# A change to a kernel

A Trainium2 kernel in raw Bass. Each change is traced through the code before it is run; then its result is given, and at the end why.

## The inputs

From the reference program:

~~~python
kernel_name = 'mk_decoder_postln_d1_seqx_r4_ef8fb2'
~~~

The reference program's inputs, by name, type and shape:

~~~text
x: float32 [16, 256, 256]
ctx_1024: float32 [16, 77, 256]
L0_attn_in_w: float32 [512, 256]
L0_attn_in_b: float32 [512]
L0_attn_conv_w: float32 [512, 1, 4]
L0_attn_conv_b: float32 [512]
L0_attn_xp_w: float32 [32, 512]
L0_attn_xp_b: float32 [32]
L0_attn_out_w: float32 [256, 16]
L0_attn_out_b: float32 [256]
L0_xattn_gamma_media: float32 [256]
L0_xattn_beta_media: float32 [256]
L0_xattn_gamma_lat: float32 [256]
L0_xattn_beta_lat: float32 [256]
L0_xattn_Wq: float32 [256, 1024]
L0_xattn_bq: float32 [1024]
L0_xattn_Wkv: float32 [256, 2048]
L0_xattn_bkv: float32 [2048]
L0_xattn_Wo: float32 [1024, 256]
L0_xattn_bo: float32 [256]
L0_ffn_expert_embeddings: float32 [8, 256]
L0_ffn_first_linear: float32 [8, 512, 256]
L0_ffn_second_linear: float32 [8, 256, 512]
~~~

## The kernel

This version passes the check below. Parts that the changes do not touch are left out, as marked.

~~~python
from contextlib import ExitStack
import numpy as np
import concourse.bass as bass
from concourse import mybir
F32 = mybir.dt.float32
F32R = mybir.dt.float32r
U32 = mybir.dt.uint32
ALU = mybir.AluOpType
ACT = mybir.ActivationFunctionType
AX = mybir.AxisListType
P = 128
B, S, D = 16, 256, 256
# ... lines 13 to 16 left out
E, I = 8, 512
NTOK = B * S
CAP = NTOK // E
EPS = 1e-5
KD = D // P
NT = S // P
# ... lines 23 to 25 left out
KT = 3
KROWS = [P, P, CTX]
ROW = D + 4
ST = CAP // P
QSCALE = float(DH) ** -0.5
S0, T0, AVB, WOB, G0, NG = 0, 2, 3, 4, 5, 3
V_INB, V_CW, V_CB, V_BQ, V_BK, V_BV = 0, 4, 20, 24, 32, 40
V_GM, V_BM, V_GL, V_BL, V_N = 48, 50, 52, 54, 56
UNITS = [
# ... lines 35 to 46 left out
def need(eng, sem, value):
    if isinstance(value, int) and value <= 0:
        return
    eng.wait_ge(sem, value)
def at(b, value):
    return isinstance(b, int) and b == value
def build(nc, x, xT, ctxt, in_w, xp_w, out_w, vecs, vec16, Wq, Wkv, Wo, bo, emb, W1, W2, out):
    slots = nc.dram_tensor("slots", (E * CAP + 4 * P, ROW), F32).ap()
    accd = nc.dram_tensor("accd", (NTOK + CAP, D), F32).ap()
    top = ExitStack()
    with top:
        def sb(name, shape, dt=F32, where=top):
            return where.enter_context(nc.sbuf_tensor(name, shape, dt))
        def sem(name):
            return top.enter_context(nc.semaphore(name))
        ps = top.enter_context(nc.psum_tensor("ps", [P, 8, 512], F32))
        ident = sb("ident", [P, P])
        powm = sb("powm", [P, 4])
# ... lines 65 to 93 left out
        trash = s1("trash", [P, NT, 2])
        tokf = s1("tokf", [P, NT])
# ... lines 96 to 142 left out
        xrow = s1("xrow", [P, NT, ROW])
# ... lines 144 to 146 left out
        idxf = s1("idxf", [P, NT, 2])
        mask = s1("mask", [P, NT, 2, E])
        dd = s1("dd", [P, NT])
        w2u = s1("w2u", [P, NT])
        den = s1("den", [P, NT])
        wgt = s1("wgt", [P, NT, 2])
        gate = s1("gate", [P, NT])
        tot = s1("tot", [P, NT, E])
        seen = s1("seen", [P, NT, E])
        prod = s1("prod", [P, NT * 2, E])
        rank = s1("rank", [P, NT, 2])
        keep = s1("keep", [P, NT, 2])
        slot_a = s1("slot_a", [P, NT, 2])
        slot_b = s1("slot_b", [P, NT, 2])
        slot_u = s1("slot_u", [P, NT * 2], U32)
        one.close()
# ... lines 163 to 173 stand in the diff
        h_hi = s2("h_hi", [P, I // P, CAP], F32R)
        h_lo = s2("h_lo", [P, I // P, CAP], F32R)
        yo = [s2(f"yo{i}", [P, ST, D]) for i in range(2)]
        ef = s2("ef", [P, 1])
        wa = s2("wa", [P, ST])
# ... lines 179 to 192 stand in the diff
        xT_ld, x_ld, ctx_ld = sem("xT_ld"), sem("x_ld"), sem("ctx_ld")
        const_set, initr_set, init_st, zero_set = sem("const_set"), sem("initr_set"), sem("init_st"), sem("zero_set")
        w_hi_set, w_lo_set, xpw_set = sem("w_hi_set"), sem("w_lo_set"), sem("xpw_set")
        bvb_set, cvec_mm, cvec_set = sem("bvb_set"), sem("cvec_mm"), sem("cvec_set")
        passed, bq_set = sem("passed"), sem("bq_set")
        s_mm, nmx_set, exp_set, rinv_set, norm_set = (
            sem("s_mm"), sem("nmx_set"), sem("exp_set"), sem("rinv_set"), sem("norm_set"))
        t_mm, pTh_set, pTl_set, av_mm, oTh_set, oTl_set, wo_mm = (
            sem("t_mm"), sem("pTh_set"), sem("pTl_set"), sem("av_mm"), sem("oTh_set"), sem("oTl_set"), sem("wo_mm"))
        k_mm, kh_set, kl_set = sem("k_mm"), sem("kh_set"), sem("kl_set")
        q_mm, qh_set, ql_set = sem("q_mm"), sem("qh_set"), sem("ql_set")
        v_mm, vh_set, vl_set = sem("v_mm"), sem("vh_set"), sem("vl_set")
        in_mm, hp_set, tap_set, cv_set, th_set, h2_set = (
            sem("in_mm"), sem("hp_set"), [sem(f"tap_set{i}") for i in range(NC)], sem("cv_set"), sem("th_set"), sem("h2_set"))
        xp_mm, e1_set, ut_set, th2_set, dec_set, gt_set, inp_set, ys_set = (
            sem("xp_mm"), sem("e1_set"), sem("ut_set"), sem("th2_set"), sem("dec_set"), sem("gt_set"),
            sem("inp_set"), sem("ys_set"))
        op_mm, xa_set, ast_set, amv_set, avv_set, ars_set = (
            sem("op_mm"), sem("xa_set"), sem("ast_set"), sem("amv_set"), sem("avv_set"), sem("ars_set"))
        lnp_set, x1p_set, x1_set, ln_mm, lnf_set = (
            sem("lnp_set"), sem("x1p_set"), sem("x1_set"), sem("ln_mm"), sem("lnf_set"))
        xst_set, xmv_set, xvv_set, xrs_set, cxn_set, ctx_mm, cxf_set = (
            sem("xst_set"), sem("xmv_set"), sem("xvv_set"), sem("xrs_set"), sem("cxn_set"), sem("ctx_mm"), sem("cxf_set"))
        kvh_set, kvl_set = sem("kvh_set"), sem("kvl_set")
        xb_set, cst_set, cmv_set, cvv_set, crs_set, x2_set, x2_st = (
            sem("xb_set"), sem("cst_set"), sem("cmv_set"), sem("cvv_set"), sem("crs_set"), sem("x2_set"), sem("x2_st"))
        x2T_mm, x2T_set, dots_mm, m8_set, i8_set, idx_set, mask_set, dd_set, w2u_set, den_set, w1_set = (
            sem("x2T_mm"), sem("x2T_set"), sem("dots_mm"), sem("m8_set"), sem("i8_set"), sem("idx_set"),
            sem("mask_set"), sem("dd_set"), sem("w2u_set"), sem("den_set"), sem("w1_set"))
# ... lines 222 to 227 stand in the diff
            sem("xt_mm"), sem("xth_set"), sem("xtl_set"), sem("h_mm"), sem("hh_set"), sem("hl_set"), sem("o_mm"), sem("yo_set"))
        ef_set, wab_set, wsl_set, tku_set, add_done = (
            sem("ef_set"), sem("wab_set"), sem("wsl_set"), sem("tku_set"), sem("add_done"))
        fx_ld, fst_set, fmv_set, fvv_set, frs_set, fnm_set, fy_set, out_st = (
            [sem(f"fx_ld{i}") for i in range(LC)], sem("fst_set"), sem("fmv_set"), sem("fvv_set"), sem("frs_set"),
            sem("fnm_set"), sem("fy_set"), sem("out_st"))
        def need_apart(eng, sem, value):
            need(eng, sem, value)
# ... lines 236 to 246 left out
        def units(slot, have):
            at = sum(len(u) for u in UNITS[:slot])
# ... lines 249 to 259 left out
        def bodies(eng, body):
            nxt, prv, att = {"nxt"}, {"prv"}, {"att"}
# ... lines 262 to 276 left out
        CHUNKS = [(wkv_v[k][:, 0:INNER], 1, k) for k in range(KD)]
# ... lines 278 to 288 left out
        def _(sp):
# ... lines 290 to 297 left out
            for c, (src, _, _) in enumerate(CHUNKS):
                dst = staged(c)
                if len(src.shape) == 3:
                    dst = dst.rearrange("p (h n) -> p h n", n=D)
                sp.dma_start(dst, src).then_inc(raw_ld[c], 16)
            sp.wait_ge(initr_set, 2)
            for e in range(E):
                sp.dma_start(slots[e * CAP:(e + 1) * CAP, :].rearrange("(s p) c -> p s c", p=P),
# ... lines 306 to 311 stand in the diff
                    need(sp, in_mm, 2 * a)
                    sp.dma_start(xts[:], xT_d[bass.ds(a, 1)].rearrange("o p k s -> (o p) k s")).then_inc(xT_ld, 16)
                    need(sp, cxn_set, a)
                    sp.dma_start(cxs[:], ctxt[bass.ds(a, 1)].rearrange("o p d -> (o p) d")).then_inc(ctx_ld, 16)
                    need(sp, xa_set, a)
                    sp.dma_start(xs[:], x_d[bass.ds(a, 1)].rearrange("o p t d -> (o p) t d")).then_inc(x_ld, 16)
                if at(b, 0):
                    sp.wait_ge(w_lo_set, len(CHUNKS))
# ... lines 320 to 361 stand in the diff
            def three(dst, hi1, lo1, hi2, lo2, first, last):
                pe.matmul(dst, hi1, lo2, start=first, stop=False, skip_group_check=True)
                pe.matmul(dst, lo1, hi2, start=False, stop=False, skip_group_check=True)
                return pe.matmul(dst, hi1, hi2, start=False, stop=last, skip_group_check=True)
            def scores(b, h):
# ... lines 367 to 371 left out
                for t in range(NT):
                    c = (h % 2) * S + t * P
                    last = three(ps[:, S0 + t, 0:KCOL], q_hi[:, h // 2 % 2, c:c + P], q_lo[:, h // 2 % 2, c:c + P],
# ... lines 375 to 406 left out
            def unit(name, idx, bb, par, g):
# ... lines 408 to 422 left out
                if name == "v":
                    j, half = idx % KT, idx // KT
# ... lines 425 to 532 left out
            def rows(e, u, loaded):
                need(pe, xsl_ld[u], loaded)
                need(pe, xtl_set, 2 * e)
                for k in range(KD):
                    for s in range(ST):
                        last = pe.transpose(ps[:, k, s * P:(s + 1) * P], xsl[u][:, s, k * P:(k + 1) * P], ident[:])
                    last.then_inc(xt_mm, 1)
            def inner(e, u):
                need(pe, xtl_set, 2 * e + 2)
                need(pe, wl_set, 2 * e + 2)
                for i in range(I // P):
                    need(pe, hl_set, 4 * e - 3 + i)
                    for k in range(KD):
                        c = slice(k * I + i * P, k * I + (i + 1) * P)
                        last = three(ps[:, 2 + i, :], w1_hi[u][:, c], w1_lo[u][:, c], xs_hi[:, k, :], xs_lo[:, k, :],
                                     k == 0, k == KD - 1)
                    last.then_inc(h_mm, 1)
            def outer(e, u):
                for pair in range(ST // 2):
                    need(pe, yo_set, 4 * e - 2 + 2 * pair)
                    for i in range(I // P):
                        if pair == 0:
                            need(pe, hl_set, 4 * e + i + 1)
                        for half in range(2):
                            s = 2 * pair + half
                            c = slice(i * D, (i + 1) * D)
                            last = three(ps[:, 6 + pair, half * D:(half + 1) * D], h_hi[:, i, s * P:(s + 1) * P],
# ... lines 560 to 572 stand in the diff
                outer(2 * i, 0)
            inner(E - 1, 1)
            outer(E - 1, 1)
        @block.scalar
        def _(act):
            IDN = ACT.Identity
            def unit(name, idx, bb, par, g):
                if name == "k":
# ... lines 581 to 583 left out
                    act.activation(k_hi[:, idx % 2, :], g[:, 0:KCOL], IDN,
                                   bias=vec[:, V_BK + idx:V_BK + idx + 1]).then_inc(kh_set, 1)
                if name == "q":
# ... lines 587 to 589 left out
                    for c in range(2):
                        h = 2 * idx + c
                        last = act.activation(q_hi[:, idx % 2, c * S:(c + 1) * S], g[:, c * S:(c + 1) * S], IDN,
                                              bias=vec[:, V_BQ + h:V_BQ + h + 1])
                    last.then_inc(qh_set, 1)
                if name == "v":
                    j, half = idx % KT, idx // KT
# ... lines 597 to 600 left out
                if name == "in":
                    need(act, in_mm, 2 * bb + idx + 1)
                    need(act, cv_set, 4 * bb - 2 + 2 * idx)
                    for c in range(2):
                        ct = 2 * idx + c
                        last = act.activation(hp[:, ct, TAPS - 1:], g[:, c * S:(c + 1) * S], IDN,
                                              bias=vec[:, V_INB + ct:V_INB + ct + 1])
# ... lines 608 to 610 left out
                    for c in range(2):
                        ct = 2 * idx + c
                        act.activation(cv[:, ct, :], hp[:, ct, 0:S], IDN, bias=vec[:, V_CB + ct:V_CB + ct + 1],
                                       scale=vec[:, V_CW + 4 * ct:V_CW + 4 * ct + 1]).then_inc(tap_set[ct], 1)
# ... lines 615 to 622 left out
                if name == "ctxT":
                    need(act, ctx_mm, bb + 1)
                    need(act, kvl_set, 3 * bb)
                    for k in range(KD):
                        last = act.activation(full[:, k, S:KEYS], g[:, k * 80:k * 80 + CTX], IDN,
                                              bias=vec[:, V_BM + k:V_BM + k + 1], scale=vec[:, V_GM + k:V_GM + k + 1])
                    last.then_inc(cxf_set, 1)
                if name == "ln":
                    need(act, ln_mm, bb + 1)
                    need(act, kvl_set, 3 * bb)
                    for k in range(KD):
                        act.activation(full[:, k, 0:S], g[:, k * S:(k + 1) * S], IDN,
                                       bias=vec[:, V_BL + k:V_BL + k + 1],
                                       scale=vec[:, V_GL + k:V_GL + k + 1]).then_inc(lnf_set, 1)
                if name == "x2T":
                    need(act, x2T_mm, bb + 1)
                    need(act, dots_mm, bb)
                    act.activation(x2T[:].rearrange("p k s -> p (k s)"), g, ACT.Copy).then_inc(x2T_set, 1)
                if name == "dots":
                    need(act, dd_set, bb + 1)
# ... lines 643 to 652 stand in the diff
                a = b + 1
                need(act, cv_set, 4 * a + 2 * u + 2)
                need(act, xp_mm, a)
                act.activation(th[:, 2 * u:2 * u + 2, :], cv[:, 2 * u:2 * u + 2, :], ACT.Tanh,
                               scale=0.5).then_inc(th_set, 1)
# ... lines 658 to 660 left out
            def body(b, par, have, had):
                for h in range(H):
                    n = 8 * b + h
                    here = "att" in have
                    prev = here if h else "prv" in have
                    prev2 = here if h > 1 else "prv" in have
                    if prev2:
                        need(act, av_mm, n - 1)
                        need(act, wo_mm, n - 3)
                        act.activation(oT_hi[:, h % 2, :], ps[:, AVB, 0:S], ACT.Copy).then_inc(oTh_set, 1)
                    if here:
                        need(act, nmx_set, n + 1)
                        need(act, t_mm, 2 * n - 2)
                        for t in range(NT):
                            act.activation(prob[:, h % 2, t, 0:KEYS], ps[:, S0 + t, 0:KEYS], ACT.Exp,
                                           bias=nmx[:, h % 2, t:t + 1],
# ... lines 677 to 693 left out
                    for c in SPLIT_AT[h] if at(b, -1) else ():
                        _, which, half = CHUNKS[c]
# ... lines 696 to 702 left out
            def xparts(e):
                for k in range(KD):
                    need(act, xt_mm, 2 * e + k + 1)
                    need(act, h_mm, 4 * e)
                    act.activation(xs_hi[:, k, :], ps[:, k, :], ACT.Copy).then_inc(xth_set, 1)
            def relu(e):
                for i in range(I // P):
                    need(act, h_mm, 4 * e + i + 1)
                    need(act, o_mm, 2 * e)
                    act.activation(h_hi[:, i, :], ps[:, 2 + i, :], ACT.Relu).then_inc(hh_set, 1)
            def result(e, u):
                need(act, wsl_set, e + 1)
                need(act, add_done, 64 * (e - 1))
                for s in range(ST):
                    if s % 2 == 0:
                        need(act, o_mm, 2 * e + s // 2 + 1)
                    act.activation(yo[u][:, s, :], ps[:, 6 + s // 2, (s % 2) * D:(s % 2 + 1) * D], ACT.Copy,
                                   scale=wsl[u][:, s:s + 1]).then_inc(yo_set, 1)
            xparts(0)
            parts(1, 1)
# ... lines 723 to 741 stand in the diff
            def minus(dst, src, hi):
                return dve.tensor_tensor(dst, src, ap(hi), ALU.subtract)
            def unit(name, idx, bb, par, g):
                if name == "k":
                    n = 8 * bb + idx
                    need(dve, kh_set, n + 1)
                    dve.scalar_tensor_tensor(out=k_lo[:, idx % 2, :], in0=g[:, 0:KCOL],
                                             scalar=vec[:, V_BK + idx:V_BK + idx + 1], in1=ap(k_hi[:, idx % 2, :]),
                                             op0=ALU.add, op1=ALU.subtract).then_inc(kl_set, 1)
# ... lines 751 to 759 left out
                if name == "v":
                    j, half = idx % KT, idx // KT
# ... lines 762 to 826 left out
            def silu(a, u):
                need(dve, th_set, 2 * a + u + 1)
                o = (slice(None), slice(2 * u, 2 * u + 2), slice(None))
                dve.scalar_tensor_tensor(out=th[o], in0=th[o], scalar=1.0, in1=cv[o], op0=ALU.add,
                                         op1=ALU.mult).then_inc(h2_set, 1)
            dve.wait_ge(vec_ld, 16)
            dve.tensor_scalar(vec[:, V_BQ:V_BQ + H], vec[:, V_BQ:V_BQ + H], QSCALE, None, ALU.mult).then_inc(bq_set, 1)
# ... lines 834 to 841 left out
            for i in range(2):
                for part in (kv_hi[i], kv_lo[i]):
                    last = dve.memset(ap(part[:, :, KEYS:KCOL]), 0.0)
            last.then_inc(zero_set, 1)
            dve.wait_ge(bq_set, 1)
# ... lines 847 to 852 stand in the diff
                minus(w2_lo[u][:], w2r, w2_hi[u][:]).then_inc(wl_set, 1)
            def context_stats(b, par):
                need(dve, ctx_ld, 16 * b + 32)
                dve.bn_stats(x_st[:], cxs[:]).then_inc(xst_set, 1)
                need_apart(dve, xst_set, b + 2)
                dve.bn_aggr(x_mv[:], x_st[:]).then_inc(xmv_set, 1)
                need(dve, xmv_set, b + 2)
                dve.tensor_scalar(x_vv[:], x_mv[:, 1:2], EPS, None, ALU.add).then_inc(xvv_set, 1)
# ... lines 861 to 864 left out
            def latents(b, par):
                need(dve, ars_set, b + 2)
                need(dve, ln_mm, b + 1)
                for t in range(NT):
                    dve.tensor_scalar(lnp[:, t, :], xa[:, t, :], a_mv[:, t, 0:1], a_rs[:, 1, t:t + 1],
                                      ALU.subtract, ALU.mult).then_inc(lnp_set, 1)
# ... lines 871 to 876 left out
            def residual(b, par):
                need(dve, wo_mm, 8 * b)
                need(dve, x1_set, b)
                dve.tensor_tensor(xb[:].rearrange("p t d -> p (t d)"), ps[:, WOB, :],
                                  x1[1 - par][:].rearrange("p t d -> p (t d)"), ALU.add).then_inc(xb_set, 1)
            def residual_stats(b, par):
                need(dve, xb_set, b)
                for t in range(NT):
                    dve.bn_stats(c_st[:, t, :], xb[:, t, :]).then_inc(cst_set, 1)
                for t in range(NT):
                    need_apart(dve, cst_set, 2 * b - 1 + t)
# ... lines 888 to 893 stand in the diff
                need(dve, den_set, b)
                dve.reciprocal(wgt[:, :, 0], den[:]).then_inc(w1_set, 1)
            def t_(ct, k):
                return "nxt", lambda b, par: tap(b + 1, ct, k)
            STEPS_AT = {
                (0, "A"): [("nxt", context_stats)],
                (0, "D"): [t_(0, 1), t_(1, 1)],
                (1, "A"): [t_(0, 2)],
                (1, "B"): [t_(1, 2)],
                (1, "C"): [t_(0, 3)],
                (1, "D"): [t_(1, 3), ("prv", residual)],
                (2, "A"): [t_(2, 1)],
                (2, "B"): [t_(3, 1)],
                (2, "C"): [("prv", residual_stats), ("nxt", lambda b, par: silu(b + 1, 0))],
                (2, "D"): [t_(2, 2)],
                (3, "A"): [t_(3, 2)],
                (3, "B"): [t_(2, 3)],
# ... lines 911 to 918 stand in the diff
                    if who in have:
                        step(b, par)
            def body(b, par, have, had):
                for h in range(H):
                    n = 8 * b + h
                    here = "att" in have
                    prev = here if h else "prv" in have
                    prev2 = here if h > 1 else "prv" in have
                    if here:
                        need(dve, s_mm, n + 1)
                        dve.tensor_reduce(nmx[:, h % 2, :], ps[:, S0:S0 + NT, 0:KEYS], AX.X, ALU.max,
                                          negate=True).then_inc(nmx_set, 1)
                    if prev2:
                        need(dve, oTh_set, n - 1)
                        minus(oT_lo[:, h % 2, :], ps[:, AVB, 0:S], oT_hi[:, h % 2, :]).then_inc(oTl_set, 1)
                    steps(b, par, h, "A", have)
# ... lines 935 to 937 left out
                    steps(b, par, h, "B", have)
# ... lines 939 to 957 left out
                    steps(b, par, h, "D", have)
                    if at(b, B - 1) and h == 0:
                        parts(0, 0)
                    for c in SPLIT_AT[h] if at(b, -1) else ():
                        _, which, half = CHUNKS[c]
# ... lines 963 to 973 left out
            def xparts(e):
                for k in range(KD):
                    need(dve, xth_set, 2 * e + k + 1)
                    minus(xs_lo[:, k, :], ps[:, k, :], xs_hi[:, k, :]).then_inc(xtl_set, 1)
            def relu(e):
                for i in range(I // P):
                    need(dve, hh_set, 4 * e + i + 1)
                    dve.scalar_tensor_tensor(out=h_lo[:, i, :], in0=ps[:, 2 + i, :], scalar=0.0, in1=ap(h_hi[:, i, :]),
                                             op0=ALU.max, op1=ALU.subtract).then_inc(hl_set, 1)
            def weights(e, u, half):
                need(dve, xsl_ld[u], half)
                need(dve, add_done, 64 * (e - 1))
                need(dve, yo_set, 4 * e - 4)
                dve.tensor_copy(tku[u][:], xsl[u][:, :, D]).then_inc(tku_set, 1)
                need(dve, ef_set, e + 1)
                dve.scalar_tensor_tensor(out=wa[:], in0=xsl[u][:, :, D + 3], scalar=ef[:], in1=xsl[u][:, :, D + 1],
                                         op0=ALU.is_equal, op1=ALU.mult).then_inc(wab_set, 1)
                dve.scalar_tensor_tensor(out=wb[:], in0=xsl[u][:, :, D + 3], scalar=ef[:], in1=xsl[u][:, :, D + 2],
                                         op0=ALU.not_equal, op1=ALU.mult).then_inc(wab_set, 1)
# ... lines 993 to 1030 stand in the diff
            pool.memset(upper[:], 1.0).then_inc(route_step, 1)
            pool.memset(ones[:], 1.0)
            pool.memset(powm[:], -0.5)
            pool.memset(seen[:], 0.0)
            pool.memset(initr[:], 0.0).then_inc(initr_set, 1)
            pool.iota(iota8[:], [[1, E]], 0, 0, allow_small_or_imprecise_dtypes=True)
            pool.iota(trash[:].rearrange("p t c -> p (t c)"), [[P, 2 * NT]], E * CAP, 1,
                      allow_small_or_imprecise_dtypes=True)
            pool.iota(tokf[:], [[P, NT]], 0, 1, allow_small_or_imprecise_dtypes=True)
            pool.wait_ge(route_step, 2)
            pool.affine_select(out=ident[:], in_=ident[:], compare_op=ALU.not_equal, fill=1.0, base=0,
                               pattern=[[-1, P]], channel_multiplier=1)
            pool.affine_select(out=upper[:], in_=upper[:], compare_op=ALU.is_ge, fill=0.0, base=0,
# ... lines 1044 to 1049 stand in the diff
                    n = 8 * b + h
                    if h == 1 and "nxt" in have:
                        a = b + 1
                        need(pool, xvv_set, a + 1)
                        pool.tensor_tensor(x_rs[:], x_vv[:], powm[0:CTX, 0:1], ALU.pow).then_inc(xrs_set, 1)
                        need(pool, ctx_mm, a)
                        need_apart(pool, xrs_set, a + 1)
                        pool.tensor_scalar(cxn[:], cxs[:], x_mv[:, 0:1], x_rs[:], ALU.subtract,
                                           ALU.mult).then_inc(cxn_set, 1)
                    if "att" in have:
                        need_apart(pool, rinv_set, n + 1)
                        for t in range(NT):
                            pool.tensor_scalar(prob[:, h % 2, t, 0:KEYS], prob[:, h % 2, t, 0:KEYS],
                                               rinv[:, h % 2, t:t + 1], 1.0, ALU.mult, ALU.mult).then_inc(norm_set, 1)
                    if h == 2 and "prv" in have:
                        need(pool, cvv_set, b)
                        pool.tensor_tensor(c_rs[:], c_vv[:], powm[:, 0:NT], ALU.pow).then_inc(crs_set, 1)
# ... lines 1067 to 1073 left out
                    if "nxt" in have:
# ... lines 1075 to 1079 left out
                        if h == 5:
                            need(pool, avv_set, 2 * a + 2)
                            pool.tensor_tensor(a_rs[:].rearrange("p c t -> p (c t)"),
                                               a_vv[:].rearrange("p c t -> p (c t)"), powm[:],
                                               ALU.pow).then_inc(ars_set, 1)
                        if h == 6:
                            need(pool, kvh_set, 3 * a + 2)
                            pool.tensor_tensor(kv_lo[1 - par][:, 0, 0:S], full[:, 0, 0:S],
                                               ap(kv_hi[1 - par][:, 0, 0:S]), ALU.subtract).then_inc(kvl_set, 1)
                        if h == 7:
                            for t in range(NT):
                                pool.tensor_scalar(x1[1 - par][:, t, :], xa[:, t, :], a_mv[:, t, 0:1],
                                                   a_rs[:, 0, t:t + 1], ALU.subtract, ALU.mult).then_inc(x1p_set, 1)
                            need(pool, x1p_set, 2 * a + 2)
                            need(pool, cvec_set, 1)
                            pool.tensor_tensor(x1[1 - par][:], x1[1 - par][:],
                                               cvec[:].unsqueeze(1).broadcast_to([P, NT, D]),
# ... lines 1097 to 1104 stand in the diff
                        need(pool, mask_set, b)
                        pool.tensor_tensor(mask[:, :, 1, :], mask[:, :, 1, :],
                                           gate[:].unsqueeze(2).broadcast_to([P, NT, E]), ALU.mult
                                           ).then_inc(route_step, 1)
                        need_apart(pool, route_step, r + 3)
                        pool.tensor_tensor(tot[:], mask[:, :, 0, :], mask[:, :, 1, :], ALU.add).then_inc(tot_set, 1)
                        need(pool, tot_set, b)
                        need(pool, seen_set, 2 * b - 2)
                        pool.tensor_tensor(seen[:, 1, :], seen[:, 0, :], tot[:, 0, :], ALU.add).then_inc(seen_set, 1)
                        pool.tensor_copy(xrow[:, :, D], tokf[:])
                        pool.tensor_copy(xrow[:, :, D + 1:D + 3], wgt[:])
# ... lines 1116 to 1122 stand in the diff
                        pool.tensor_tensor(seen[:, 0, :], seen[:, 1, :], tot[:, 1, :], ALU.add).then_inc(seen_set, 1)
                        need_apart(pool, rank_set, b)
                        pool.tensor_scalar(keep[:], rank[:], float(CAP), None, ALU.is_le).then_inc(route_step, 1)
                        pool.tensor_scalar(slot_a[:], idxf[:], float(CAP), -1.0, ALU.mult,
                                           ALU.add).then_inc(route_step, 1)
                        need(pool, route_step, r + 2)
                        pool.tensor_tensor(keep[:, :, 1], keep[:, :, 1], gate[:], ALU.mult).then_inc(route_step, 1)
                        pool.tensor_tensor(slot_b[:], slot_a[:], rank[:], ALU.add).then_inc(route_step, 1)
                        need(pool, route_step, r + 4)
                        pool.tensor_tensor(slot_a[:], slot_b[:], trash[:], ALU.subtract).then_inc(route_step, 1)
                        need(pool, route_step, r + 5)
                        pool.tensor_tensor(slot_b[:], slot_a[:], keep[:], ALU.mult).then_inc(route_step, 1)
                        need(pool, route_step, r + 6)
                        pool.tensor_tensor(slot_a[:], slot_b[:], trash[:], ALU.add).then_inc(route_step, 1)
                        need_apart(pool, route_step, r + 7)
# ... lines 1138 to 1148 stand in the diff
                need(pool, add_done, 64 * e)
                for s in range(ST):
                    need_apart(pool, yo_set, 4 * e + s + 1)
                    pool.indirect_dma_start(accd, bass.IndirectOffsetOnAxis(tku[u][:, s:s + 1], 0), yo[u][:, s, :],
                                            None, compute_op=ALU.add).then_inc(add_done, 16)
            add(0, 0)
            with pool.Fori(1, E // 2) as i:
                add(2 * i - 1, 1)
                add(2 * i, 0)
# ... lines 1158 to 1164 stand in the diff
    g = {k: np.asarray(v) for k, v in inputs.items()}
    def cols(v):
        return v.reshape(-1, P).T
    def blocks(m):
        return m.reshape(-1, P, m.shape[-1]).transpose(1, 0, 2)
# ... lines 1170 to 1203 left out
~~~

## The check

Each version is built for the chip and then run in the instruction-level simulator with its race detector on. The run must end, and the outputs must be finite and agree with the reference within bounds. A version can fail by a data race, a semaphore race, a deadlock, NaN or inf, wrong values, a read of memory that it has not written, or a refusal by the build. The simulator fills memory that was never written with NaN and refuses most reads of bytes that still belong to an earlier tile.

## Change 1, to the kernel above

~~~diff
--- before.py
+++ after.py
@@ -163,11 +163,14 @@
         two = ExitStack()
         def s2(name, shape, dt=F32):
             return sb(name, shape, dt, two)
+        wraw = s2("wraw", [P, E - 1, 2, 1024])
         w1_hi = [w1_hi0, s2("w1_hi1", [P, KD * I], F32R)]
         w1_lo = [w1_lo0, s2("w1_lo1", [P, KD * I], F32R)]
         w2_hi = [w2_hi0, s2("w2_hi1", [P, I // P * D], F32R)]
         w2_lo = [w2_lo0, s2("w2_lo1", [P, I // P * D], F32R)]
         w1r, w2r = raw[:, 0, :], raw[:, 1, :]
+        def weights_in(e):
+            return (w1r, w2r) if e == 0 else (wraw[:, e - 1, 0, :], wraw[:, e - 1, 1, :])
         xsl = [xsl0, s2("xsl1", [P, ST, ROW])]
         xs_hi = s2("xs_hi", [P, KD, CAP], F32R)
         xs_lo = s2("xs_lo", [P, KD, CAP], F32R)
@@ -179,14 +182,16 @@
         wb = s2("wb", [P, ST])
         wsl = [s2(f"wsl{i}", [P, ST]) for i in range(2)]
         tku = [s2(f"tku{i}", [P, ST], U32) for i in range(2)]
-        LR = 4
-        LC = NTOK // (P * LR)
-        fx = s2("fx", [P, LC, LR, D])
-        f_st = s2("f_st", [P, LC, LR, 6])
-        f_mv = s2("f_mv", [P, LC, LR, 2])
-        f_vv = s2("f_vv", [P, LC, LR])
-        f_rs = s2("f_rs", [P, LC, LR])
-        f_nm = s2("f_nm", [P, LC, LR])
+        FR = [1, 1, 2] + [4] * 6 + [2, 1, 1]
+        LC, FN = len(FR), sum(FR)
+        FO = [sum(FR[:c]) for c in range(LC)]
+        assert FN * P == NTOK
+        fx = s2("fx", [P, FN, D])
+        f_st = s2("f_st", [P, FN, 6])
+        f_mv = s2("f_mv", [P, FN, 2])
+        f_vv = s2("f_vv", [P, FN])
+        f_rs = s2("f_rs", [P, FN])
+        f_nm = s2("f_nm", [P, FN])
         two.close()
         vec_ld, inw_ld, xpr_ld, small_ld = sem("vec_ld"), sem("inw_ld"), sem("xpr_ld"), sem("small_ld")
         raw_ld = [sem(f"raw_ld{i}") for i in range(8)]
@@ -222,6 +227,8 @@
         route_step, tot_set, cum_mm, seen_set, prod_set, rank_set, slot_set, sc_done = (
             sem("route_step"), sem("tot_set"), sem("cum_mm"), sem("seen_set"), sem("prod_set"), sem("rank_set"),
             sem("slot_set"), sem("sc_done"))
+        wr_ld, step_set = [sem("wr_ld0"), sem("wr_ld1")], sem("step_set")
+        xs0_ld = [sem("xs0_ld0"), sem("xs0_ld1")]
         w1r_ld, w2r_ld, xsl_ld = sem("w1r_ld"), sem("w2r_ld"), [sem("xsl_ld0"), sem("xsl_ld1")]
         wh_set, wl_set = sem("wh_set"), sem("wl_set")
         xt_mm, xth_set, xtl_set, h_mm, hh_set, hl_set, o_mm, yo_set = (
@@ -306,6 +313,10 @@
                              initr[:]).then_inc(init_st, 16)
             sp.dma_start(accd[NTOK:NTOK + CAP, :].rearrange("(s p) c -> p s c", p=P),
                          initr[:, :, 0:D]).then_inc(init_st, 16)
+            def expert_weights(experts, group):
+                for e in experts:
+                    for part, w in enumerate((W1, W2)):
+                        sp.dma_start(wraw[:, e - 1, part, :], w[e]).then_inc(wr_ld[group], 16)
             def body(b, par, have, had):
                 if "nxt" in have and not at(b, -1):
                     a = b + 1
@@ -320,42 +331,39 @@
                     sp.wait_ge(cvec_mm, 1)
                     sp.dma_start(w1r, W1[0]).then_inc(w1r_ld, 16)
                     sp.dma_start(w2r, W2[0]).then_inc(w2r_ld, 16)
+                if at(b, B):
+                    sp.wait_ge(wo_mm, 8 * B)
+                    sp.wait_ge(cvec_set, 1)
+                    expert_weights(range(1, 4), 0)
                 if "prv" in have:
                     c = b - 1
                     need(sp, x2_set, 2 * c + 2)
                     sp.dma_start(acc_rows[bass.ds(c, 1)].rearrange("o p t d -> (o p) t d"),
                                  xrow[:, :, 0:D]).then_inc(x2_st, 16)
             bodies(sp, body)
-            sp.wait_ge(wl_set, 2)
-            sp.dma_start(w1r, W1[1]).then_inc(w1r_ld, 16)
-            sp.dma_start(w2r, W2[1]).then_inc(w2r_ld, 16)
-            sp.wait_ge(seen_set, 2 * B)
+            sp.wait_ge(seen_set, 2 * B - 1)
             sp.wait_ge(rank_set, B)
             sp.wait_ge(x2_st, 16 * B)
             sp.wait_ge(sc_done, 64 * B)
-            for e in range(2):
-                sp.dma_start(xsl[e][:], slots[e * CAP:(e + 1) * CAP, :].rearrange("(s p) c -> p s c", p=P)
-                             ).then_inc(xsl_ld[e], 16)
             slot_rows = slots[0:E * CAP, :].rearrange("(e s p) c -> e p s c", p=P, e=E)
-            with sp.Fori(1, E // 2) as i:
-                for u in range(2):
-                    e = 2 * i + u
-                    sp.wait_ge(wl_set, 2 * e)
-                    sp.dma_start(w1r, W1[bass.ds(e, 1)].rearrange("o p n -> (o p) n")).then_inc(w1r_ld, 16)
-                    sp.dma_start(w2r, W2[bass.ds(e, 1)].rearrange("o p n -> (o p) n")).then_inc(w2r_ld, 16)
-                    sp.wait_ge(xt_mm, 2 * (e - 1))
-                    sp.wait_ge(wsl_set, e - 1)
-                    sp.wait_ge(tku_set, e - 1)
-                    sp.dma_start(xsl[u][:], slot_rows[bass.ds(e, 1)].rearrange("o p s c -> (o p) s c")
-                                 ).then_inc(xsl_ld[u], 16)
+            for s in range(0, ST, 2):
+                sp.dma_start(xsl[0][:, s:s + 2, :], slot_rows[0][:, s:s + 2, :]).then_inc(xs0_ld[s // 2], 16)
+            sp.dma_start(xsl[1][:], slot_rows[1]).then_inc(xsl_ld[1], 16)
+            sp.wait_ge(xt_mm, 2)
+            expert_weights(range(4, E), 1)
+            for e in range(2, E):
+                sp.wait_ge(xt_mm, 2 * (e - 1))
+                sp.wait_ge(wsl_set, e - 1)
+                sp.wait_ge(tku_set, e - 1)
+                sp.dma_start(xsl[e % 2][:], slot_rows[e]).then_inc(xsl_ld[e % 2], 16)
             sp.wait_ge(add_done, 64 * E)
-            fin = accd[0:NTOK, :].rearrange("(c p r) d -> c p r d", p=P, r=LR)
+            def rows_of(d, c):
+                return d[P * FO[c]:P * (FO[c] + FR[c]), :].rearrange("(p r) d -> p r d", p=P)
             for c in range(LC):
-                sp.dma_start(fx[:, c], fin[c]).then_inc(fx_ld[c], 16)
-            outv = out.rearrange("(c p r) d -> c p r d", p=P, r=LR)
+                sp.dma_start(fx[:, FO[c]:FO[c] + FR[c], :], rows_of(accd, c)).then_inc(fx_ld[c], 16)
             for c in range(LC):
                 sp.wait_ge(fy_set, c + 1)
-                sp.dma_start(outv[c], fx[:, c]).then_inc(out_st, 16)
+                sp.dma_start(rows_of(out, c), fx[:, FO[c]:FO[c] + FR[c], :]).then_inc(out_st, 16)
             sp.wait_ge(out_st, 16 * LC)
         @block.tensor
         def _(pe):
@@ -560,13 +568,19 @@
                                          h_lo[:, i, s * P:(s + 1) * P], w2_hi[u][:, c], w2_lo[u][:, c],
                                          i == 0 and half == 0, i == I // P - 1)
                     last.then_inc(o_mm, 1)
-            rows(0, 0, 16)
+            for s in range(ST):
+                if s % 2 == 0:
+                    pe.wait_ge(xs0_ld[s // 2], 16)
+                for k in range(KD):
+                    last = pe.transpose(ps[:, k, s * P:(s + 1) * P], xsl[0][:, s, k * P:(k + 1) * P], ident[:])
+                    if s == ST - 1:
+                        last.then_inc(xt_mm, 1)
             inner(0, 0)
             rows(1, 1, 16)
             outer(0, 0)
             with pe.Fori(1, E // 2) as i:
                 inner(2 * i - 1, 1)
-                rows(2 * i, 0, 16 * i + 16)
+                rows(2 * i, 0, 16 * i)
                 outer(2 * i - 1, 1)
                 inner(2 * i, 0)
                 rows(2 * i + 1, 1, 16 * i + 16)
@@ -643,10 +657,15 @@
                     need(act, slot_set, bb)
                     act.activation(w2u[:], dd[:], ACT.Exp).then_inc(w2u_set, 1)
             def parts(e, u):
-                need(act, w1r_ld, 16 * e + 16)
+                w1r, w2r = weights_in(e)
+                if e:
+                    act.wait_ge(wr_ld[e // 4], 96 + 32 * (e // 4))
+                else:
+                    act.wait_ge(w1r_ld, 16)
                 need(act, h_mm, 4 * e - 4)
                 act.activation(w1_hi[u][:], w1r, ACT.Copy).then_inc(wh_set, 1)
-                need(act, w2r_ld, 16 * e + 16)
+                if e == 0:
+                    act.wait_ge(w2r_ld, 16)
                 need(act, o_mm, 2 * e - 2)
                 act.activation(w2_hi[u][:], w2r, ACT.Copy).then_inc(wh_set, 1)
             def tanh_half(b, u):
@@ -723,19 +742,19 @@
             relu(0)
             xparts(1)
             result(0, 0)
-            with act.Fori(1, E // 2) as i:
-                for e, u in ((2 * i - 1, 1), (2 * i, 0)):
-                    parts(e + 1, 1 - u)
-                    relu(e)
-                    xparts(e + 1)
-                    result(e, u)
+            for e in range(1, E - 1):
+                u = e % 2
+                parts(e + 1, 1 - u)
+                relu(e)
+                xparts(e + 1)
+                result(e, u)
             relu(E - 1)
             result(E - 1, 1)
             for c in range(LC):
                 act.wait_ge(fnm_set, c + 1)
-                for r in range(LR):
-                    last = act.activation(fx[:, c, r, :], fx[:, c, r, :], IDN, bias=f_nm[:, c, r:r + 1],
-                                          scale=f_rs[:, c, r:r + 1])
+                for r in range(FO[c], FO[c] + FR[c]):
+                    last = act.activation(fx[:, r, :], fx[:, r, :], IDN, bias=f_nm[:, r:r + 1],
+                                          scale=f_rs[:, r:r + 1])
                 last.then_inc(fy_set, 1)
         @block.vector
         def _(dve):
@@ -847,6 +866,7 @@
             dve.wait_ge(small_ld, 64)
             dve.wait_ge(const_set, 1)
             def parts(e, u):
+                w1r, w2r = weights_in(e)
                 need(dve, wh_set, 2 * e + 1)
                 minus(w1_lo[u][:], w1r, w1_hi[u][:]).then_inc(wl_set, 1)
                 need(dve, wh_set, 2 * e + 2)
@@ -888,6 +908,41 @@
                     dve.bn_aggr(c_mv[:, t, :], c_st[:, t, :]).then_inc(cmv_set, 1)
                 need(dve, cmv_set, 2 * b)
                 dve.tensor_scalar(c_vv[:], c_mv[:, :, 1], EPS, None, ALU.add).then_inc(cvv_set, 1)
+            def last_counts(b, par):
+                if not at(b, B):
+                    return
+                dve.wait_ge(w2u_set, B)
+                dve.tensor_scalar(gate[:], w2u[:], 0.0, None, ALU.is_gt).then_inc(step_set, 1)
+                dve.memset(keep[:, :, 0], 1.0)
+                dve.wait_ge(step_set, 1)
+                dve.wait_ge(mask_set, B)
+                dve.tensor_tensor(mask[:, :, 1, :], mask[:, :, 1, :],
+                                  gate[:].unsqueeze(2).broadcast_to([P, NT, E]), ALU.mult).then_inc(step_set, 1)
+                dve.wait_ge(step_set, 2)
+                dve.tensor_tensor(tot[:], mask[:, :, 0, :], mask[:, :, 1, :], ALU.add).then_inc(tot_set, 1)
+                dve.wait_ge(tot_set, B)
+                dve.wait_ge(seen_set, 2 * B - 2)
+                dve.tensor_tensor(seen[:, 1, :], seen[:, 0, :], tot[:, 0, :], ALU.add).then_inc(seen_set, 1)
+            def last_places(b, par):
+                if not at(b, B):
+                    return
+                dve.tensor_copy(keep[:, :, 1], gate[:]).then_inc(step_set, 1)
+                dve.tensor_scalar(slot_b[:], idxf[:], float(CAP), -1.0, ALU.mult, ALU.add).then_inc(step_set, 1)
+                dve.wait_ge(step_set, 4)
+                dve.tensor_tensor(slot_b[:], slot_b[:], trash[:], ALU.subtract).then_inc(step_set, 1)
+            def last_slots(b, par):
+                if not at(b, B):
+                    return
+                dve.wait_ge(step_set, 5)
+                dve.wait_ge(rank_set, B)
+                dve.tensor_tensor(slot_a[:], slot_b[:], rank[:], ALU.add).then_inc(step_set, 1)
+                dve.scalar_tensor_tensor(out=keep[:], in0=rank[:], scalar=float(CAP), in1=keep[:], op0=ALU.is_le,
+                                         op1=ALU.mult).then_inc(step_set, 1)
+                dve.wait_ge(step_set, 7)
+                dve.tensor_tensor(slot_a[:], slot_a[:], keep[:], ALU.mult).then_inc(step_set, 1)
+                dve.wait_ge(step_set, 8)
+                dve.tensor_tensor(slot_u[:], slot_a[:].rearrange("p t c -> p (t c)"),
+                                  trash[:].rearrange("p t c -> p (t c)"), ALU.add).then_inc(slot_set, 1)
             def first_weight(b, par):
                 need(dve, w2u_set, b)
                 dve.tensor_scalar(den[:], w2u[:], 1.0, None, ALU.add).then_inc(den_set, 1)
@@ -911,8 +966,10 @@
                 (3, "C"): [t_(3, 3)],
                 (4, "A"): [("nxt", lambda b, par: silu(b + 1, 1))],
                 (4, "C"): [("nxt", context_hi)],
-                (6, "A"): [("nxt", latents), ("prv", first_weight)],
+                (6, "A"): [("nxt", latents), ("prv", last_counts), ("prv", first_weight),
+                           ("prv", last_places)],
                 (6, "D"): [("nxt", latents_hi)],
+                (7, "D"): [("prv", last_slots)],
             }
             def steps(b, par, h, place, have):
                 for who, step in STEPS_AT.get((h, place), ()):
@@ -993,38 +1050,41 @@
                 need(dve, wab_set, 2 * e + 2)
                 dve.tensor_tensor(wsl[u][:], wa[:], wb[:], ALU.add).then_inc(wsl_set, 1)
                 dve.tensor_scalar(ef[:], ef[:], 1.0, None, ALU.add).then_inc(ef_set, 1)
-            dve.wait_ge(xsl_ld[0], 16)
+            for half in range(2):
+                dve.wait_ge(xs0_ld[half], 16)
             dve.memset(ef[:], 0.0).then_inc(ef_set, 1)
             xparts(0)
-            weights(0, 0, 16)
+            weights(0, 0, 0)
             parts(1, 1)
             relu(0)
             xparts(1)
             weights(1, 1, 16)
-            with dve.Fori(1, E // 2) as i:
-                for e, u, half in ((2 * i - 1, 1, 16 * i + 16), (2 * i, 0, 16 * i + 16)):
-                    parts(e + 1, 1 - u)
-                    relu(e)
-                    xparts(e + 1)
-                    weights(e + 1, 1 - u, half)
+            for e in range(1, E - 1):
+                u = e % 2
+                parts(e + 1, 1 - u)
+                relu(e)
+                xparts(e + 1)
+                weights(e + 1, 1 - u, 16 * ((e + 1) // 2) + (16 if u == 0 else 0))
             relu(E - 1)
             for c in range(LC + 1):
                 if c < LC:
+                    own = slice(FO[c], FO[c] + FR[c])
                     dve.wait_ge(fx_ld[c], 16)
-                    for r in range(LR):
-                        last = dve.bn_stats(f_st[:, c, r, :], fx[:, c, r, :])
+                    for r in range(FO[c], FO[c] + FR[c]):
+                        last = dve.bn_stats(f_st[:, r, :], fx[:, r, :])
                     last.then_inc(fst_set, 1)
                 if c:
+                    old = slice(FO[c - 1], FO[c - 1] + FR[c - 1])
                     dve.wait_ge(frs_set, c)
-                    dve.scalar_tensor_tensor(out=f_nm[:, c - 1, :], in0=f_mv[:, c - 1, :, 0], scalar=-1.0,
-                                             in1=f_rs[:, c - 1, :], op0=ALU.mult, op1=ALU.mult).then_inc(fnm_set, 1)
+                    dve.scalar_tensor_tensor(out=f_nm[:, old], in0=f_mv[:, old, 0], scalar=-1.0,
+                                             in1=f_rs[:, old], op0=ALU.mult, op1=ALU.mult).then_inc(fnm_set, 1)
                 if c < LC:
                     dve.wait_ge(fst_set, c + 1)
-                    for r in range(LR):
-                        last = dve.bn_aggr(f_mv[:, c, r, :], f_st[:, c, r, :])
+                    for r in range(FO[c], FO[c] + FR[c]):
+                        last = dve.bn_aggr(f_mv[:, r, :], f_st[:, r, :])
                     last.then_inc(fmv_set, 1)
                     dve.wait_ge(fmv_set, c + 1)
-                    dve.tensor_scalar(f_vv[:, c, :], f_mv[:, c, :, 1], EPS, None, ALU.add).then_inc(fvv_set, 1)
+                    dve.tensor_scalar(f_vv[:, own], f_mv[:, own, 1], EPS, None, ALU.add).then_inc(fvv_set, 1)
         @block.gpsimd
         def _(pool):
             pool.memset(ident[:], 0.0).then_inc(route_step, 1)
@@ -1044,6 +1104,12 @@
                                pattern=[[1, P]], channel_multiplier=-1).then_inc(const_set, 1)
             pool.wait_ge(initr_set, 1)
             pool.iota(initr[:, :, D], [[P, ST]], NTOK, 1, allow_small_or_imprecise_dtypes=True).then_inc(initr_set, 1)
+            def scatter():
+                for t in range(NT):
+                    for c in range(2):
+                        pool.indirect_dma_start(
+                            slots, bass.IndirectOffsetOnAxis(slot_u[:, 2 * t + c:2 * t + c + 1], 0),
+                            xrow[:, t, :], None).then_inc(sc_done, 16)
             STEPS = 11
             def body(b, par, have, had):
                 for h in range(H):
@@ -1097,8 +1163,18 @@
                                                ALU.add).then_inc(x1_set, 1)
                     if h == 6 and "prv" in have:
                         need(pool, w1_set, b)
+                        r = 2 + STEPS * (b - 1)
+                        if at(b, B):
+                            pool.tensor_copy(xrow[:, :, D], tokf[:])
+                            pool.tensor_copy(xrow[:, :, D + 3], idxf[:, :, 0])
+                            pool.tensor_tensor(wgt[:, :, 1], w2u[:], wgt[:, :, 0], ALU.mult).then_inc(route_step, 1)
+                            pool.wait_ge(route_step, r + 1)
+                            pool.tensor_copy(xrow[:, :, D + 1:D + 3], wgt[:]).then_inc(route_step, 1)
+                            pool.wait_ge(route_step, r + 2)
+                            pool.wait_ge(slot_set, B)
+                            scatter()
+                            continue
                         pool.tensor_tensor(wgt[:, :, 1], w2u[:], wgt[:, :, 0], ALU.mult).then_inc(route_step, 1)
-                        r = 2 + STEPS * (b - 1)
                         need_apart(pool, route_step, r + 1)
                         pool.tensor_scalar(gate[:], wgt[:, :, 1], 0.0, None, ALU.is_gt).then_inc(route_step, 1)
                         need(pool, route_step, r + 2)
@@ -1116,7 +1192,7 @@
                         pool.tensor_copy(xrow[:, :, D + 3], idxf[:, :, 0]).then_inc(route_step, 1)
                         need_apart(pool, route_step, r + 4)
                         pool.tensor_scalar(tokf[:], tokf[:], float(S), 0.0, ALU.add, ALU.add)
-                    if h == 7 and "prv" in have:
+                    if h == 7 and "prv" in have and not at(b, B):
                         r = 2 + STEPS * (b - 1) + 4
                         need(pool, cum_mm, b)
                         need(pool, seen_set, 2 * b - 1)
@@ -1138,11 +1214,7 @@
                         pool.tensor_copy(slot_u[:], slot_a[:].rearrange("p t c -> p (t c)")).then_inc(slot_set, 1)
                         need_apart(pool, slot_set, b)
                         need(pool, init_st, 16 * (E + 1))
-                        for t in range(NT):
-                            for c in range(2):
-                                pool.indirect_dma_start(
-                                    slots, bass.IndirectOffsetOnAxis(slot_u[:, 2 * t + c:2 * t + c + 1], 0),
-                                    xrow[:, t, :], None).then_inc(sc_done, 16)
+                        scatter()
             bodies(pool, body)
             def add(e, u):
                 need(pool, tku_set, e + 1)
@@ -1158,7 +1230,7 @@
             add(E - 1, 1)
             for c in range(LC):
                 pool.wait_ge(fvv_set, c + 1)
-                pool.tensor_tensor(f_rs[:, c, :], f_vv[:, c, :], powm[:, 0:LR], ALU.pow).then_inc(frs_set, 1)
+                pool.tensor_tensor(f_rs[:, FO[c]:FO[c] + FR[c]], f_vv[:, FO[c]:FO[c] + FR[c]], powm[:, 0:FR[c]], ALU.pow).then_inc(frs_set, 1)
 def kernel(**inputs):
     import concourse.bacc as bacc
     from concourse.bass_utils import run_bass_kernel_spmd
~~~

### Trace

1. Diff in order.
 - s2: `wraw` [P,7,2,1024] added at the front of `two`; `weights_in`.
 - Final buffers reshaped from [P,8,4,..] to [P,32,..], with `FR`, `FO`, `LC`.
 - Semaphores `wr_ld`, `step_set`, `xs0_ld` added.
 - SP: `expert_weights`, an early load at b = B, split `xsl[0]` load, static expert loop, new `rows_of`.
 - PE: `rows(0,..)` written out over banks 0 and 1; `rows(2i,0,16*i)`.
 - Scalar: `parts` waits, unrolled experts, final loop.
 - Vector: `last_counts`, `last_places`, `last_slots`, unrolled experts, final loop.
 - Pool: `scatter`, short path at b = B, h = 6, no h = 7 work there, final pow.

2. Final shapes. FR = 1,1,2, six 4s, 2,1,1: 4+24+4 = 32, and 32*128 = 4096 = NTOK. LC = 12. FO runs 0,1,2,4,...,24,28,30,31. `rows_of` uses rows P*FO[c] to P*(FO[c]+FR[c]) for both accd and out, with p outer and r inner, so load and store agree. `powm[:, 0:FR[c]]` stays within [P,4]. In the vector loop, c=0 does stats, aggregate and variance; c=1 waits frs 1 and writes f_nm for slice 0:1; c=12 writes slice 31:32. The scalar loop waits `fnm_set` c+1. `f_mv[:, old, 0]` and `f_rs[:, old]` are both [P,FR]. SP waits 16*LC. This closes.

3. Semaphores. New ones: 2+1+2, plus 4 from LC 8 to 12, so 9. The printed declarations sum to roughly 145 before the change; the Trainium skill's overview gives the 256 on the core, of which some are reserved. Likely no refusal there.

4. Weight counts. Group 0 covers experts 1..3: 6 DMAs, 96. Group 1 covers 4..7: 8 DMAs, 128. `act.wait_ge(wr_ld[e // 4], 96 + 32 * (e // 4))` gives 96 and 128, the full totals, so no partial completion can satisfy them. For e=0 the old `w1r_ld` and `w2r_ld` at 16 stay. Vector `parts` reads the same source after `wh_set`, which follows the scalar wait. `wraw[:, e-1]` reaches index 6 for e=7, in bounds.

5. Overlay. Does the early load at b = B hit live phase-one memory? `one.close()` precedes `two`, so `wraw[:,0:3]`, 24 KiB, lies on the start of the `one` stack. Its guards are `sp.wait_ge(wo_mm, 8 * B)` and `cvec_set`, which end attention reads and the constant-vector work. At that moment `xrow`, `idxf`, `mask`, `trash` and `slot_u` are still live. `xrow` onward come after lines 96 to 142; what precedes `trash` is in left-out lines 65 to 93. The offset of `trash` and `tokf` cannot be settled from print. The guards suit attention weights placed first, but the point stays open. Experts 4..7 wait `xt_mm` 2, which follows the slot loads, which follow `sc_done` 64*B, so nothing in `one` is live by then.

6. Space. `wraw` adds 57344 bytes. Printed s2 then holds about 141 KiB: 56 wraw, 16 weights, 4 xsl1, 8 xs, 16 h, 8 yo, 32 fx and small ones. The `top` buffers are partly left out, so no total can be formed.

7. Other s2 tensors moved 56 KiB up. `xsl[1]` is loaded after `seen_set`, `rank_set`, `x2_st` and `sc_done`. `w1_hi[1]` is written after scalar `xparts(0)`, behind `xt_mm`. `ef` is set after both `xs0_ld` waits. All follow the scatters' completion, which follows the last vector routing step through `slot_set`. Closed.

8. `xsl` counts. `xs0_ld[0]` and `[1]` reach 16 each. `xsl_ld[0]` now counts experts 2,4,6: 16,32,48; PE waits 16*i: 16,32,48. Slot 1 counts 1,3,5,7: 16 to 64; PE waits 16, then 16*i+16. Vector: e=1 waits 16 for expert 2; e=2 waits 32 for expert 3; e=3 waits 32 for expert 4; e=6 waits 64 for expert 7. Overwrite for e=2 waits `xt_mm` 2, `wsl_set` 1, `tku_set` 1: both readers are done. `weights(0,0,0)` skips its wait, but `for half in range(2): dve.wait_ge(xs0_ld[half], 16)` stands earlier.

9. PE first rows. At s=3, k=0 gives `xt_mm` 1 and k=1 gives 2. Could scalar read bank 0 while PE writes it? After the first increment only bank 1 is written, and the skill's PSUM page puts collisions at bank and quadrant. MATMULs complete in order. Closed.

10. Last routing, ownership. Does the vector write of `gate`, `keep`, `tot` or `slot_a` meet Pool's block B-1 reads? `dve.wait_ge(w2u_set, B)` follows scalar `need(act, slot_set, bb)` with bb = B-1. Pool increments `slot_set` after its reads of `gate`, `keep` and `tot[:,1]`; each Q7 core takes its instructions in order and completion needs all eight, so all those reads are past. `seen` additionally waits 2B-2. `tot_set` and `slot_set` get their last increment from the vector engine only after Pool's earlier ones, so no wait is ambiguous. The guard for `slot_u` against the previous scatter sits with the xrow refill in left-out lines; the passing Pool copy shows no nearer wait either, and the x2 to dots to routing chain leads into this vector step.

11. Same-engine hazards. `step_set`: gate 1 (waited), mask 2 (waited), keep copy 3, slot_b 4 (waited), subtract 5 (waited), slot_a 6, keep 7 (waited), multiply 8 (waited), then slot_u. The `keep[:, :, 0]` memset precedes several waited instructions. `seen_set` 2B-1 feeds the running counts. `trash` was set before `const_set`, which vector waited. Each read after write has a wait.

12. Values. The slot is (idx*CAP-1-trash+rank)*keep+trash, keep = (rank<=CAP)*[1, gate]: the old formula. gate from w2u>0 agrees with w2u/(1+w2u)>0 for ordinary exponentials. `tokf` is copied before any further addition. Integers are small and exact in fp32.

13. Pool at b = B. r = 2+11*(B-1); the product gives r+1, waited; the wgt copy gives r+2, waited; then `slot_set` B and the scatter. Metadata columns D..D+3 are all written. Can this stop? Vector reaches (7,"D") needing `rank_set` B, fed by `tot_set` and `seen_set` from vector itself and `cum_mm`; no printed Pool work past this point at B feeds it. The rank code is left out, though the old Pool step at h = 7 needed it too. `seen_set` ends at 2B-1, matching SP's new wait. `init_st` was waited in earlier blocks.

14. SP at b = B waits for `wo_mm` before its x2 store. The last output projection does not need that store, so no cycle shows.

15. Weighing: no counted wait, hazard or shape fails. The riskiest access is the early `wraw` load over phase-one memory, held by `wo_mm` 8B and `cvec_set`; its layout and the space total remain partly unseen. The forecast is a pass.

Verdict before the run: it passes the check (chance of passing: 80 in 100).

### Result

The version passed the check. It also gave the right result on a Trainium2 chip.

## Why change 1 passed

A near version failed with a semaphore race:

~~~text
SemaphoreRace: PE (I-2610) waits for semaphore $216 xsl_ld0 >= 16, which can be met by SP (I-173) (incremented it to 16) and also by SP (I-174) (incremented it to 32): on hardware the wait may pass after either.
~~~

From that version to this one:

~~~diff
--- before.py
+++ after.py
@@ -229,4 +229,5 @@
             sem("slot_set"), sem("sc_done"))
         wr_ld, step_set = [sem("wr_ld0"), sem("wr_ld1")], sem("step_set")
+        xs0_ld = [sem("xs0_ld0"), sem("xs0_ld1")]
         w1r_ld, w2r_ld, xsl_ld = sem("w1r_ld"), sem("w2r_ld"), [sem("xsl_ld0"), sem("xsl_ld1")]
         wh_set, wl_set = sem("wh_set"), sem("wl_set")
@@ -347,5 +348,5 @@
             slot_rows = slots[0:E * CAP, :].rearrange("(e s p) c -> e p s c", p=P, e=E)
             for s in range(0, ST, 2):
-                sp.dma_start(xsl[0][:, s:s + 2, :], slot_rows[0][:, s:s + 2, :]).then_inc(xsl_ld[0], 16)
+                sp.dma_start(xsl[0][:, s:s + 2, :], slot_rows[0][:, s:s + 2, :]).then_inc(xs0_ld[s // 2], 16)
             sp.dma_start(xsl[1][:], slot_rows[1]).then_inc(xsl_ld[1], 16)
             sp.wait_ge(xt_mm, 2)
@@ -570,5 +571,5 @@
             for s in range(ST):
                 if s % 2 == 0:
-                    pe.wait_ge(xsl_ld[0], 8 * s + 16)
+                    pe.wait_ge(xs0_ld[s // 2], 16)
                 for k in range(KD):
                     last = pe.transpose(ps[:, k, s * P:(s + 1) * P], xsl[0][:, s, k * P:(k + 1) * P], ident[:])
@@ -580,5 +581,5 @@
             with pe.Fori(1, E // 2) as i:
                 inner(2 * i - 1, 1)
-                rows(2 * i, 0, 16 * i + 32)
+                rows(2 * i, 0, 16 * i)
                 outer(2 * i - 1, 1)
                 inner(2 * i, 0)
@@ -1050,8 +1051,9 @@
                 dve.tensor_tensor(wsl[u][:], wa[:], wb[:], ALU.add).then_inc(wsl_set, 1)
                 dve.tensor_scalar(ef[:], ef[:], 1.0, None, ALU.add).then_inc(ef_set, 1)
-            dve.wait_ge(xsl_ld[0], 32)
+            for half in range(2):
+                dve.wait_ge(xs0_ld[half], 16)
             dve.memset(ef[:], 0.0).then_inc(ef_set, 1)
             xparts(0)
-            weights(0, 0, 32)
+            weights(0, 0, 0)
             parts(1, 1)
             relu(0)
@@ -1063,5 +1065,5 @@
                 relu(e)
                 xparts(e + 1)
-                weights(e + 1, 1 - u, 16 * ((e + 1) // 2) + (16 if u == 0 else 32))
+                weights(e + 1, 1 - u, 16 * ((e + 1) // 2) + (16 if u == 0 else 0))
             relu(E - 1)
             for c in range(LC + 1):
~~~

The easiest place to break is the split load of `xsl[0]` for expert 0. SP issues two DMAs back to back, with no wait between them, and PE starts transposing after the first half. The line that keeps it right is `.then_inc(xs0_ld[s // 2], 16)`, matched by `pe.wait_ge(xs0_ld[s // 2], 16)`. Each half has its own semaphore, and 16 is its full count.

The near version put both halves on `xsl_ld[0]`, and PE waited for 16 and then 32 (`8 * s + 16` at s = 0 and 2). The message names PE (I-2610) waiting for `xsl_ld0 >= 16`, which SP (I-173) or SP (I-174) can meet. The rule is in the message and in the Trainium skill's DMA page: with two DMAs in flight on one semaphore, engine completions of the later one can fill the count before the earlier has landed.

`xsl_ld[0]` now counts only experts 2, 4 and 6, reaching 16, 32 and 48, which match `rows(2 * i, 0, 16 * i)` and the vector counts. Each later load on it follows `xt_mm` at `2 * (e - 1)`, so the previous one has landed and been read by PE. Vector waits for both halves before `weights(0, 0, 0)`. The grouped `wr_ld` loads are safe for another reason: their waits, 96 and 128, are the full totals.

The trace in hindsight. The forecast was right. Step 8 decided it: its counts for `xs0_ld`, `xsl_ld[0]` and `xsl_ld[1]` all recount correctly. It did not say why the two halves need separate semaphores, although step 4 applied the related full-total rule to `wr_ld`. Step 3's 145 semaphores plus 9 also recounts.

Steps 5 and 6 left the early `wraw` load over phase-one memory and the space total open, because the allocations are left out. The run settles that the build fits and that the race detector found nothing there. Step 10's guard for `slot_u`, and step 13's rank code, also rested on left-out lines; the pass reports no fault there.

To carry over. When one load is split so that a consumer can start on the first part, check that an intermediate wait cannot be met by the other part's DMA. Then recount every later wait on the old semaphore, on each engine that reads the buffer.
